# A change to a kernel

A Trainium2 kernel in raw Bass. Each change is traced through the code before it is run; then its result is given, and at the end why.

## The inputs

From the reference program:

~~~python
kernel_name = 'mk_gnn_resnorm_d4_gnn_r64_39b743'
~~~

The reference program's inputs, by name, type and shape:

~~~text
x: float32 [50000, 128]
src: int32 [25000]
dst: int32 [25000]
edge_weight: float32 [25000]
edge_weight1: float32 [25000, 1]
L0_gnn_W_edge: float32 [257, 128]
L0_gnn_b_edge: float32 [128]
L0_gnn_W_node: float32 [256, 128]
L0_gnn_b_node: float32 [128]
L1_gnn_q_w0: float32 [128, 128]
L1_gnn_q_b0: float32 [128]
L1_gnn_k_w0: float32 [128, 128]
L1_gnn_k_b0: float32 [128]
L1_gnn_v_w0: float32 [128, 128]
L1_gnn_v_b0: float32 [128]
L1_gnn_s_w0: float32 [128, 128]
L1_gnn_s_b0: float32 [128]
L1_gnn_q_w1: float32 [128, 128]
L1_gnn_q_b1: float32 [128]
L1_gnn_k_w1: float32 [128, 128]
L1_gnn_k_b1: float32 [128]
L1_gnn_v_w1: float32 [128, 128]
L1_gnn_v_b1: float32 [128]
L1_gnn_s_w1: float32 [128, 128]
L1_gnn_s_b1: float32 [128]
L2_gnn_W_l: float32 [128, 128]
L2_gnn_b_l: float32 [128]
L2_gnn_W_r: float32 [128, 128]
L2_gnn_b_r: float32 [128]
L2_gnn_W_e: float32 [1, 128]
L2_gnn_att: float32 [4, 32]
L2_gnn_bias: float32 [128]
L2_gnn_ln_w: float32 [128]
L2_gnn_ln_b: float32 [128]
L3_gnn_W: float32 [128, 128]
~~~

## The kernel

This version passes the check below. Parts that the changes do not touch are left out, as marked.

~~~python
from contextlib import ExitStack
import concourse.bass as bass
from concourse import mybir
from concourse.alu_op_type import AluOpType as ALU
F32 = mybir.dt.float32
BF16 = mybir.dt.bfloat16
I32 = mybir.dt.int32
U8 = mybir.dt.uint8
ACT = mybir.ActivationFunctionType
AX_X = mybir.AxisListType.X
P = 128
NODES, EDGES = 50000, 25000
TILE = 512
STEPS = 49
# ... lines 15 to 20 left out
EPS = 1e-5
# ... lines 22 to 29 left out
        self.slot = self.at(2)
        self.half = self.turn(2)
# ... lines 32 to 38 left out
    def tile(self, lag):
        t = Tile(self.i, self.c - lag)
        return None if isinstance(t.n, int) and not 0 <= t.n < STEPS else t
# ... lines 42 to 46 left out
def run_steps(lag, step):
    for c in range(STEPS + lag):
        step(Step(0, c))
def tiles_in_slot(s, slots=2):
    return (STEPS + slots - 1 - s) // slots
def wait(eng, sem, value):
    if not (isinstance(value, int) and value <= 0):
        eng.wait_ge(sem, value)
def quarters(ap):
    return [ap[:, P * j:P * (j + 1)] for j in range(TILE // P)]
def edge_index(columns, n, j):
    return bass.IndirectOffsetOnAxis(ap=columns[:, 4 * n + j:4 * n + j + 1], axis=0)
def by_row(ap):
    return ap.rearrange("p (j f) -> p j f", f=P)
def edge_rows(table, n):
    return table[bass.ds(NODE_ROWS + n * TILE, TILE), :].rearrange("(j p) f -> p j f", p=P)
def node_rows(table, n):
    return table[bass.ds(n * 2 * TILE, 2 * TILE), :].rearrange("(b p j) f -> p b (j f)", b=2, p=P)
# ... lines 65 to 72 left out
def setup(nc, io, h):
    with ExitStack() as ctx:
        ctx.enter_context(nc.cleanup_on_exit())
        sem = lambda name: nc.alloc_semaphore("i_" + name)
        sb = lambda name, shape, dt=F32: ctx.enter_context(nc.sbuf_tensor("i_" + name, shape, dt))
        bank = lambda name: ctx.enter_context(nc.psum_tensor("i_" + name, [P, TILE], F32))
        src_slots, past_slots = 6, 3
        dst_next, same, at_end = (sb(n, [P, COLS], I32) for n in ("dst_next", "same", "at_end"))
        here, prior = sb("here", [HALF, 2 * P], I32), sb("prior", [HALF, 2 * P], I32)
# ... lines 82 to 87 stand in the diff
        up_hi, up_hi_i, up_lo = sb("up_hi", [P, COLS]), sb("up_hi_i", [P, COLS], I32), sb("up_lo", [P, COLS])
# ... lines 89 to 101 left out
        turned_rows = sb("turned_rows", [P, COLS])
        psw, psm, psr, psc, psy = (bank(n) for n in ("psw", "psm", "psr", "psc", "psy"))
        psb = [bank(f"psb{k}") for k in range(2)]
        src_landed = [sem(f"src_landed{s}") for s in range(src_slots)]
# ... lines 106 to 117 stand in the diff
        n_index, n_loads = [0], [0]
        @block.sync
        def _(sp):
            for dst, src in ((h.src_i[:, :], io["src"]), (h.w["ident"][:, :], io["ident"]),
                             (h.dst_i[:, :], io["dst"]), (dst_next[:, :], io["dst_next"]),
# ... lines 123 to 159 left out
        def _(dve):
            links = [0]
            def link(ins):
                links[0] += 1
                ins.then_inc(chain, 1)
                dve.wait_ge(chain, links[0])
# ... lines 166 to 245 left out
            for k in range(2):
                link(nc.vector.tensor_tensor(h.b_vs[:, k:k + 1], h.col(f"v_b{k}"), h.col(f"s_b{k}"), ALU.add))
            link(nc.vector.tensor_tensor(h.w_lr[:, :], h.w["w_l"][:, :], h.w["w_r"][:, :], ALU.add))
            link(nc.vector.tensor_scalar(h.att_m[:, :], h.w["blocks4"][:, :], h.col("att"), None, ALU.mult))
            link(nc.vector.tensor_scalar(h.x01b_node[:, :], h.col("b_node"), 0.01, None, ALU.mult))
            link(nc.vector.tensor_scalar(h.x01b_edge[:, :], h.col("b_edge"), 0.01, None, ALU.mult))
# ... lines 252 to 257 stand in the diff
                part = slice(P * g, P * (g + 1))
                nc.vector.scalar_tensor_tensor(out=found[:, part], in0=unfound[:, part], scalar=carry_col[:, g:g + 1],
                                               in1=found[:, part], op0=ALU.mult, op1=ALU.add).then_inc(whole_ready, 1)
            dve.wait_ge(mean_ready, 1)
            link(nc.vector.tensor_scalar(rowm[:, 0:1], psm[:, 0:1], 1.0 / EDGES, None, ALU.mult))
# ... lines 263 to 268 stand in the diff
            link(nc.vector.tensor_copy(h.dst_row[:, :], psr[:, 0:COLS]))
        @block.tensor
        def _(pe):
            ident, one = h.w["ident"], ones[0:1, 0:1]
# ... lines 273 to 317 left out
                                           ident[0:HALF, 0:HALF], start=True, stop=True)
# ... lines 319 to 324 stand in the diff
# ... lines 325 to 394 left out
        sem = lambda name: nc.alloc_semaphore("e_" + name)
        sb = lambda name, shape, dt=F32: ctx.enter_context(nc.sbuf_tensor(name, shape, dt))
# ... lines 397 to 400 left out
        xn, nodeT = sb("xn", [P, 2, 2, TILE]), sb("nodeT", [P, 2, 2, TILE])
# ... lines 402 to 404 left out
        cen, sq = sb("cen", [P, cen_slots, 3, TILE]), sb("sq", [P, 3, TILE])
        var, lnv, rstd = sb("var", [P, 2, 12]), sb("lnv", [P, 12]), sb("rstd", [P, 2, 12])
        xo, xb = sb("xo", [P, 2, 3, TILE]), sb("xb", [P, 2, 2, TILE])
        psT, psZ, psY, psE = ps("psT", 2), ps("psZ", 1), ps("psY", 3), ps("psE", 2)
        node_landed, erow_landed, node_stored, edge_stored, xb_stored = [
            [sem(f"{n}{s}") for s in range(2)] for n in (
                "node_landed", "erow_landed", "node_stored", "edge_stored", "xb_stored")]
# ... lines 412 to 421 left out
            def step(t):
                n = t.tile(0).n
                pool.wait_ge(e_turned, n + 1)
                soon = n + ROW_SLOTS
                if soon < STEPS:
                    pool.wait_ge(h.xs0_landed[soon % ROW_SLOTS], 64 * (soon // ROW_SLOTS))
                    for j in range(4):
                        gather_src(pool, io, h, 4 * soon + j)
                for k in range(dst_rows_by(n), dst_rows_by(n + 1)):
                    pool.wait_ge(h.xd0_landed[k // 4 % EARLY_TILES], 64 * (k // 4 // EARLY_TILES))
                    gather_dst(pool, io, h, k)
# ... lines 433 to 439 left out
            def step(t):
                now, (g, a, b) = t.tile(0), t.group(4)
                if now:
                    s = now.slot
                    wait(sp, n_turned, now.n - 1)
                    sp.dma_start(xn[:, s, :, :], node_rows(x0, now.n)).then_inc(node_landed[s], 16)
                    wait(sp, z_ready, now.n - 1)
                    sp.dma_start(erow[0:1, s, :], io["ew"][:, bass.ds(now.n * TILE, TILE)]).then_inc(erow_landed[s], 16)
                store_group(sp, g, a, b, t, x1, xo, out_ready, node_stored, edge_stored)
                if g and a == 0:
                    sp.wait_ge(xb_ready, g.n + 1)
                    sp.dma_start(node_rows(io["x1b"], g.n), xb[:, g.slot, :, :]).then_inc(xb_stored[g.slot], 16)
# ... lines 452 to 462 left out
            def centred(dst, src):
                for o, x in zip(quarters(dst), quarters(src)):
                    ins = nc.tensor.matmul(o, x, h.w["center"][:, :], start=True, stop=True)
                return ins
# ... lines 467 to 631 left out
    for rows, columns, landed in ((xs, h.src_row, src_landed), (xd, h.dst_row, dst_landed)):
# ... lines 633 to 646 left out
        sem = lambda name: nc.alloc_semaphore(tag + name)
        sb = lambda name, shape, dt=F32: ctx.enter_context(nc.sbuf_tensor(tag + name, shape, dt))
        bank = lambda name: ctx.enter_context(nc.psum_tensor(tag + name, [P, TILE], F32))
        table, result = (io["x1"], io["h1"]) if layer == 0 else (io["h1"], io["x2"])
        w_q, w_k, w_v = (h.w[f"{k}{layer}"] for k in "qkv")
        w_s = h.w["s0"] if layer == 0 else h.s1c
        to_rows = h.w["ident"] if layer == 0 else h.w["center"]
# ... lines 654 to 662 left out
        xn, xnT = sb("xn", [P, 2, 2, TILE]), sb("xnT", [P, 2, 2, TILE])
# ... lines 664 to 667 left out
        lnd, rden, agg = (sb(n, [P, TILE]) for n in ("lnd", "rden", "agg"))
# ... lines 669 to 671 left out
        sq = sb("sq", [P, 3, TILE]) if layer else None
        var, lnv, rstd = sb("var", [P, 2, 12]), sb("lnv", [P, 12]), sb("rstd", [P, 2, 12])
        psT = [bank(f"psT{k}") for k in range(2)]
        psQ, psV, psA = bank("psQ"), bank("psV"), bank("psA")
        psE = [bank(f"psE{k}") for k in range(3)]
        far_landed, src_landed, dst_landed, node_landed, x1n_landed, x1e_landed, node_stored, edge_stored = [
            [sem(f"{n}{s}") for s in range(2)] for n in
            ("far_landed", "src_landed", "dst_landed", "node_landed", "x1n_landed", "x1e_landed", "node_stored",
             "edge_stored")]
# ... lines 681 to 697 left out
            def step(t):
                now = t.tile(0)
                if spread:
                    gather_rows(nc, pool, h, now, table, xs, src_landed, turned)
                else:
                    gather_pair(nc, pool, h, now, table, xs, xd, src_landed, dst_landed, turned, 4)
# ... lines 704 to 821 left out
            def step(t):
                now, last = t.tile(0), t.tile(1)
                if now:
                    s = now.slot
                    turn(0, now, xs[:, s, :], src_landed[s], 64 * (now.half + 1))
                    turn(1, now, xd[:, s, :], dst_landed[s], 64 * (now.half + 1))
                    pe.wait_ge(turned_sb, 4 * now.n + 2)
                    wait(pe, kq_ready, now.n)
                    nc.tensor.matmul(psQ[:, :], w_q[:, :], xdT[:, s, :], start=True, stop=True).then_inc(q_ready, 1)
                    turn(2, now, xn[:, s, 0, :], node_landed[s], 16 * (now.half + 1))
                    turn(3, now, xn[:, s, 1, :], node_landed[s], 16 * (now.half + 1))
                    pe.wait_ge(q_sb, now.n + 1)
                    nc.tensor.matmul(psQ[:, :], w_k[:, :], xsT[:, s, :], start=True, stop=True).then_inc(k_ready, 1)
                    values(now)
                    own_rows(now, 0)
                    own_rows(now, 1)
                    alike(now)
                if last:
                    edge_products(last)
# ... lines 841 to 1021 left out
def is_tile(n):
    return 0 <= n < STEPS
def layer2(nc, io, h):
    with ExitStack() as ctx:
        ctx.enter_context(nc.cleanup_on_exit())
        sem = lambda name: nc.alloc_semaphore("g_" + name)
        sb = lambda name, shape, dt=F32: ctx.enter_context(nc.sbuf_tensor("g_" + name, shape, dt))
        ps = lambda name, banks: ctx.enter_context(nc.psum_tensor("g_" + name, [P, banks, TILE], F32))
        table = io["x2"]
        lag, ring, runs = 11, 12, 7
        heads, chunks, chunk = 4, 32, 112
        ends = lag + STEPS + 3
        logits = nc.dram_tensor("logits", (runs, 2, heads, runs * TILE), F32, kind="Internal").ap()
        shares = nc.dram_tensor("shares", (runs, 3, heads, runs * TILE), F32, kind="Internal").ap()
# ... lines 1036 to 1042 stand in the diff
        low, z, zl, zsl = (sb(n, [P, TILE]) for n in ("low", "z", "zl", "zsl"))
# ... lines 1044 to 1054 stand in the diff
        reach_row = sb("reach_row", [1, runs, heads, chunks + 1])
# ... lines 1056 to 1058 left out
        drop, expo, both = sb("drop", [P, chunk]), sb("expo", [P, 3, chunk]), sb("both", [P, chunk])
# ... lines 1060 to 1064 left out
        psT, psP, psZ, psU, psA = ps("psT", 2), ps("psP", 2), ps("psZ", 2), ps("psU", 1), ps("psA", 1)
        src_landed, dst_landed, erow_landed, alike_stored, share_landed = [[sem(f"{n}{s}") for s in range(2)] for n in (
            "src_landed", "dst_landed", "erow_landed", "alike_stored", "share_landed")]
        node_landed, x2e_landed = [[sem(f"{n}{s}") for s in range(4)] for n in ("node_landed", "x2e_landed")]
# ... lines 1069 to 1105 stand in the diff
                sp.dma_start(far[chunks * k:chunks * (k + 1), :, :],
# ... lines 1107 to 1112 left out
            for c in range(ends):
# ... lines 1114 to 1116 left out
                if is_tile(e):
                    s, k = divmod(e, runs)
                    sp.wait_ge(shares_stored, 16 * (s + 1))
                    wait(sp, agg_ready, e - 1)
                    for head in range(heads):
                        sp.dma_start(share[chunks * head:chunks * (head + 1), e % 2, :, :],
# ... lines 1123 to 1132 stand in the diff
                    for i in range(2):
# ... lines 1134 to 1153 left out
            sp.wait_ge(node_stored, 16 * STEPS)
            sp.wait_ge(edge_stored, 16 * STEPS)
            sp.wait_ge(out_stored, 16 * STEPS)
        @block.tensor
        def _(pe):
            def turned_rows(dst, src):
# ... lines 1160 to 1168 stand in the diff
                pe.wait_ge(src_landed[n % 2], 64 * (n // 2 + 1))
                turned_rows(psT[:, 0, :], xd_xs[:, n % 2, 0, :])
                turned_rows(psT[:, 1, :], xd_xs[:, n % 2, 1, :]).then_inc(e_turned, 1)
            def rows_of(dst, columns):
# ... lines 1173 to 1181 left out
            for c in range(ends):
# ... lines 1183 to 1191 left out
                if last:
# ... lines 1193 to 1196 left out
                    wait(pe, m_cols, done)
                    done = (c - 1 - runs - 2) // runs + 1
                    wait(pe, d_cols, done)
                    nc.tensor.matmul(psA[0:36, 0, :], att_a[:, :], zl[:, :], start=True, stop=False)
                    nc.tensor.matmul(psA[0:36, 0, :], att_s[:, :], zsl[:, :], start=False, stop=True).then_inc(a_ready, 1)
                if is_tile(e0):
# ... lines 1203 to 1218 stand in the diff
                    pe.wait_ge(a_kept, min(c, STEPS))
                    rows_of(psA[:, 0, :], [m_here[:, chunk - 1:chunk]]).then_inc(m_rows, 1)
                s = run_at(c, runs + 2)
                if s is not None:
# ... lines 1223 to 1236 stand in the diff
                    nc.tensor.matmul(psZ[:, 0, :], h.w["w_r"][:, :], edgeT[:, c % 2, 0, :], start=True, stop=False)
# ... lines 1238 to 1242 left out
                if s is not None:
                    pe.wait_ge(m_lined, s + 1)
                    nc.tensor.matmul(psA[:, 0, P:P + 1], m_line[:, :], ones[:, :], start=True, stop=True).then_inc(m_cols, 1)
                s = run_at(c, runs + 2)
                if s is not None:
                    pe.wait_ge(d_lined, s + 1)
# ... lines 1249 to 1270 stand in the diff
                    ins.then_inc(y_ready, 1)
        @block.scalar
        def _(act):
            nc.scalar.preload_act_table_set(LN_EXP)
            def keep_edges(n):
                act.wait_ge(e_turned, n + 1)
# ... lines 1277 to 1280 left out
            for c in range(ends):
                now, last = is_tile(c), is_tile(c - 1)
                e0, e1, e2, e3 = (c - k - lag for k in range(4))
# ... lines 1284 to 1298 stand in the diff
                    wait(act, agg_ready, c - ring + 1)
                    nc.scalar.activation(values[:, c % ring, :, :], psZ[:, :, :], ACT.Identity,
                                         bias=h.col("b_l")).then_inc(v_kept, 1)
                if last:
                    act.wait_ge(a_ready, c)
# ... lines 1304 to 1307 left out
                if is_tile(e3):
                    act.wait_ge(var2_ready, e3 + 1)
                    wait(act, rstd2_ready, e3)
                    nc.scalar.activation(lnv2[:, 0:8], var2[:, 0:8], ACT.Ln, bias=h.eps4[:, :],
                                         scale=(1.0 + EPS / 4) / P)
                    nc.scalar.activation(lnv2[:, 8:20], var2[:, :], ACT.Ln, bias=h.eps[:, :],
                                         scale=1.0 / P).then_inc(lnv2_ready, 1)
                    act.wait_ge(lnv2_ready, e3 + 1)
                    wait(act, x3_ready, e3)
# ... lines 1317 to 1336 stand in the diff
                    for j in range(4):
                        ins = nc.scalar.activation(quarters(x4o[:, 0, :])[j], quarters(pre2[:, 0, :])[j], ACT.Copy,
                                                   scale=rstd2[:, j:j + 1])
                    ins.then_inc(x4a_ready, 1)
                if now:
                    act.wait_ge(zs_ready, c + 1)
                    wait(act, zsl_ready, c)
                    nc.scalar.activation(low[:, :], psZ[:, 1, :], ACT.Identity, bias=h.x2b_self[:, :],
                                         scale=0.2).then_inc(low_ready, 1)
# ... lines 1346 to 1351 left out
                if is_tile(e1):
                    act.wait_ge(var1_ready, e1 + 1)
                    wait(act, rstd1_ready, e1)
# ... lines 1355 to 1367 stand in the diff
            def link(ins):
                links[0] += 1
                ins.then_inc(chain, 1)
                dve.wait_ge(chain, links[0])
            def scaled(dst, src, factors, blocks, ready):
                scale = factors.rearrange("p (b o) -> p b o", o=1).to_broadcast([P, 4 * blocks, P])
                nc.vector.tensor_tensor(by_row(dst.rearrange("p b n -> p (b n)")),
                                        by_row(src.rearrange("p b n -> p (b n)")), scale, ALU.mult).then_inc(ready, 1)
# ... lines 1376 to 1455 left out
            for s in range(runs):
                nc.vector.tensor_copy(reach_row[:, s, :, 1:chunks + 1],
                                      psT[0:1, s // 4, P * (s % 4):P * (s % 4 + 1)].rearrange(
                                          "o (h c) -> o h c", h=heads)).then_inc(reach_kept, 1)
            dve.wait_ge(reach_kept, runs)
# ... lines 1461 to 1503 stand in the diff
# ... lines 1504 to 1506 left out
                if is_tile(e3):
                    dve.wait_ge(rstd2_ready, e3 + 1)
                    wait(dve, node_stored, 16 * e3)
                    wait(dve, edge_stored, 16 * e3)
                    scaled(x3o[:, :, :], pre2[:, :, :], rstd2[:, 8:20], 3, x3_ready)
# ... lines 1512 to 1518 stand in the diff
# ... lines 1519 to 1523 left out
                if is_tile(e2):
                    wait(dve, x3_ready, e2)
# ... lines 1526 to 1534 stand in the diff
                    wait(dve, zl_ready, c)
                    nc.vector.tensor_tensor(z[:, :], psZ[:, 0, :], values[:, c % ring, 0, :],
                                            ALU.add).then_inc(z_added, 1)
                    dve.wait_ge(low_ready, c + 1)
                    wait(dve, a_ready, c)
                    nc.vector.scalar_tensor_tensor(out=zsl[:, :], in0=psZ[:, 1, :], scalar=h.b_self[:, :],
                                                   in1=low[:, :], op0=ALU.add, op1=ALU.max).then_inc(zsl_ready, 1)
                    dve.wait_ge(z_added, c + 1)
                    nc.vector.scalar_tensor_tensor(out=zl[:, :], in0=z[:, :], scalar=0.2, in1=z[:, :],
# ... lines 1544 to 1551 stand in the diff
        sem = lambda name: nc.alloc_semaphore("f_" + name)
        sb = lambda name, shape, dt=F32: ctx.enter_context(nc.sbuf_tensor("f_" + name, shape, dt))
        bank = lambda name: ctx.enter_context(nc.psum_tensor("f_" + name, [P, TILE], F32))
        table = io["x3"]
# ... lines 1556 to 1559 left out
        pre, sq = sb("pre", [P, 2, TILE]), sb("sq", [P, TILE])
        var, lnv, rstd = sb("var", [P, 4]), sb("lnv", [P, 4]), sb("rstd", [P, 4])
        xo = sb("xo", [P, out_slots, TILE])
        psT, psY, psE = ([bank(f"{n}{k}") for k in range(2)] for n in ("psT", "psY", "psE"))
        src_landed, x3_landed, cont_landed = [[sem(f"{n}{s}") for s in range(in_slots)] for n in (
            "src_landed", "x3_landed", "cont_landed")]
# ... lines 1566 to 1573 left out
            def step(t):
                now, old = t.tile(0), t.tile(out_lag)
                if now:
                    s = now.at(in_slots)
                    wait(pool, src_landed[s], 64 * now.turn(in_slots))
                    wait(pool, turned, now.n - in_slots + 1)
                    for j in range(4):
                        pool.indirect_dma_start(out=quarters(xs[:, s, :])[j], out_offset=None, in_=table,
                                                in_offset=edge_index(h.src_row, now.n, j)).then_inc(src_landed[s], 16)
                if old:
                    s = old.at(out_slots)
                    wait(pool, scattered[s], 64 * old.turn(out_slots))
                    pool.wait_ge(out_ready, old.n + 1)
                    for j in range(4):
                        pool.indirect_dma_start(out=io["out"], out_offset=edge_index(h.end_i, old.n, j),
                                                in_=quarters(xo[:, s, :])[j],
                                                in_offset=None, bounds_check=NODE_ROWS - 1,
                                                oob_is_err=False).then_inc(scattered[s], 16)
# ... lines 1592 to 1596 left out
            def step(t):
                now = t.tile(0)
                s = now.at(in_slots)
                wait(sp, pre_ready, now.n - in_slots + 1)
                sp.dma_start(by_row(x3r[:, s, :]), edge_rows(table, now.n)).then_inc(x3_landed[s], 16)
                wait(sp, red_ready, now.n - in_slots + 1)
                sp.dma_start(cont[:, s, :], h.cont_flat[:, bass.ds(now.n * TILE, TILE)].to_broadcast([P, TILE])
                             ).then_inc(cont_landed[s], 16)
# ... lines 1605 to 1613 left out
                        ins = nc.tensor.matmul(o, x, h.w["center"][:, :], start=True, stop=True)
# ... lines 1615 to 1631 left out
            def step(t):
                last, old, oldest = t.tile(1), t.tile(2), t.tile(3)
                if last:
                    act.wait_ge(y_ready, last.n + 1)
                    wait(act, e_ready, last.n - 1)
                    nc.scalar.activation(reluT[:, last.slot, :], psY[last.slot][:, :], ACT.Relu).then_inc(relu_ready, 1)
                if oldest:
                    act.wait_ge(var_ready, oldest.n + 1)
                    wait(act, rstd_ready, oldest.n)
                    nc.scalar.activation(lnv[:, :], var[:, :], ACT.Ln, bias=h.eps[:, :],
                                         scale=1.0 / P).then_inc(lnv_ready, 1)
                    act.wait_ge(lnv_ready, oldest.n + 1)
                    wait(act, out_ready, oldest.n)
                    nc.scalar.activation(rstd[:, :], lnv[:, :], ACT.Exp, scale=-0.5).then_inc(rstd_ready, 1)
                if old:
                    act.wait_ge(pre_ready, old.n + 1)
                    wait(act, var_ready, old.n)
                    nc.scalar.activation(sq[:, :], pre[:, old.slot, :], ACT.Square).then_inc(sq_ready, 1)
# ... lines 1650 to 1683 left out
def build(nc, io):
    with ExitStack() as ctx:
        sb = lambda name, shape, dt=F32: ctx.enter_context(nc.sbuf_tensor(name, shape, dt))
# ... lines 1687 to 1689 left out
        h.col = lambda name: h.cols[:, names_of_columns().index(name):names_of_columns().index(name) + 1]
        square = lambda name: sb(name, [P, P])
        column = lambda name: sb(name, [P, 1])
        per_edge = lambda name: sb(name, [P, COLS], I32)
# ... lines 1694 to 1699 stand in the diff
# ... lines 1700 to 1703 left out
        h.ends, h.last_row = sb("ends", [P, COLS]), sb("last_row", [STEPS, 4], I32)
        io["x1b"] = nc.dram_tensor("table_x1b", (NODE_ROWS, P), F32, kind="Internal").ap()
# ... lines 1706 to 1708 left out
        with nc.sbuf_tensor("cont", [P, EDGE_ROWS], U8) as h.cont:
            with ExitStack() as early:
# ... lines 1711 to 1713 left out
                h.xd0_landed = [nc.alloc_semaphore(f"xd0_landed{s}") for s in range(EARLY_TILES)]
                h.xs0_landed = [nc.alloc_semaphore(f"xs0_landed{s}") for s in range(ROW_SLOTS)]
# ... lines 1716 to 1733 left out
    src = padded(a["src"], NODES).astype(np.int32)
    dst = padded(a["dst"], NODES).astype(np.int32)
# ... lines 1736 to 1784 left out
~~~

## The check

Each version is built for the chip and then run in the instruction-level simulator with its race detector on. The run must end, and the outputs must be finite and agree with the reference within bounds. A version can fail by a data race, a semaphore race, a deadlock, NaN or inf, wrong values, a read of memory that it has not written, or a refusal by the build. The simulator fills memory that was never written with NaN and refuses most reads of bytes that still belong to an earlier tile.

## Change 1, to the kernel above

~~~diff
--- before.py
+++ after.py
@@ -82,6 +82,7 @@
         goes_here, far_here = sb("goes_here", [HALF, 2 * P], U8), sb("far_here", [HALF, 2 * P], BF16)
         ew1, ewsum = sb("ew1", [P, COLS]), sb("ewsum", [P, 1])
         ones, rowm = sb("ones", [P, P]), sb("rowm", [P, 2])
+        centre_w, spread_b = sb("centre_w", [P, P]), sb("spread_b", [P, P])
         dst1 = sb("dst1", [P, COLS])
         src1, src1_rows = sb("src1", [P, COLS]), sb("src1_rows", [HALF, 2 * P])
         last_dst, step_up = sb("last_dst", [P, COLS + 1]), sb("step_up", [P, COLS])
@@ -106,12 +107,12 @@
         (indexed, loaded, numbered, chain, rows_zero, src1_ready, up_ready, masks_ready, masks_stored, conts_landed,
          src1_turned, src1_kept, src1_stored, firsts_ready, up_turned, tables_ready, past_ready, block_ready, hit_ready,
          place_ready, chunks_ready, chunk_ends, carry_ready, carry_cols, whole_ready, rows_turned, rows_kept,
-         rows_flipped, sum_ready, mean_ready) = map(sem, (
+         rows_flipped, sum_ready, mean_ready, norm_rows, norm_turned) = map(sem, (
              "indexed", "loaded", "numbered", "chain", "rows_zero", "src1_ready", "up_ready", "masks_ready",
              "masks_stored", "conts_landed", "src1_turned", "src1_kept", "src1_stored", "firsts_ready", "up_turned",
              "tables_ready", "past_ready", "block_ready", "hit_ready", "place_ready", "chunks_ready", "chunk_ends",
              "carry_ready", "carry_cols", "whole_ready", "rows_turned", "rows_kept", "rows_flipped", "sum_ready",
-             "mean_ready"))
+             "mean_ready", "norm_rows", "norm_turned"))
         block = ctx.enter_context(nc.Block())
         by_chunk = lambda flat: flat.rearrange("o (g b p) -> (o b) g p", g=2, p=P)
         chunk_rows = lambda x: x[:, :].rearrange("b (g p) -> b g p", g=2)
@@ -252,6 +253,8 @@
             link(nc.vector.tensor_tensor(h.blr[:, :], h.col("b_l"), h.col("b_r"), ALU.add))
             link(nc.vector.tensor_scalar(h.x2blr[:, :], h.blr[:, :], 0.2, None, ALU.mult))
             link(nc.vector.tensor_tensor(h.bl_out[:, :], h.col("b_l"), h.col("g_bias"), ALU.add))
+            nc.vector.tensor_scalar(centre_w[:, :], h.w["center"][:, :], h.col("ln_w"), None, ALU.mult).then_inc(norm_rows, 1)
+            nc.vector.tensor_scalar(spread_b[:, :], ones[:, :], h.col("ln_b"), None, ALU.mult).then_inc(norm_rows, 1)
             dve.wait_ge(carry_cols, 1)
             link(nc.vector.tensor_copy(carry_col[:, :], psc[0:HALF, 0:2]))
             for g in range(2):
@@ -263,6 +266,9 @@
             link(nc.vector.scalar_tensor_tensor(out=h.b_self[:, :], in0=rowm[:, 0:1], scalar=h.col("w_e"),
                                                 in1=h.blr[:, :], op0=ALU.mult, op1=ALU.add))
             link(nc.vector.tensor_scalar(h.x2b_self[:, :], h.b_self[:, :], 0.2, None, ALU.mult))
+            dve.wait_ge(norm_turned, 1)
+            link(nc.vector.tensor_copy(h.twice_centred[:, :], psm[:, P:2 * P]))
+            link(nc.vector.tensor_copy(h.ln_b_row[:, :], psm[:, 2 * P:3 * P]))
             dve.wait_ge(rows_turned, 1)
             nc.vector.tensor_copy(turned_rows[:, :], psy[:, 0:COLS]).then_inc(rows_kept, 1)
             dve.wait_ge(rows_flipped, 1)
@@ -319,6 +325,10 @@
             ins.then_inc(chunk_ends, 1)
             pe.wait_ge(sum_ready, 1)
             nc.tensor.matmul(psm[:, 0:1], ones[:, :], ewsum[:, :], start=True, stop=True).then_inc(mean_ready, 1)
+            pe.wait_ge(norm_rows, 2)
+            nc.tensor.matmul(psm[:, P:2 * P], h.w["center"][:, :], centre_w[:, :], start=True, stop=True)
+            nc.tensor.matmul(psm[:, 2 * P:3 * P], spread_b[:, :], h.w["center"][:, :],
+                             start=True, stop=True).then_inc(norm_turned, 1)
             pe.wait_ge(carry_ready, 1)
             for g in range(2):
                 ins = nc.tensor.matmul(psc[0:HALF, g:g + 1], carry[:, HALF * g:HALF * (g + 1)], one,
@@ -1036,7 +1046,7 @@
         by_chunk = lambda x, s: x[s].rearrange("i h (c j) -> (h c) i j", c=chunks)
         xd_xs = sb("xd_xs", [P, 2, 2, TILE])
         edgeT, nodeT = sb("edgeT", [P, 2, 2, TILE]), sb("nodeT", [P, 2, 2, TILE])
-        xn, x2e = sb("xn", [P, 4, 2, TILE]), sb("x2e", [P, 4, TILE])
+        rows = sb("rows", [P, 4, 3, TILE])
         erow = sb("erow", [P, 2, TILE])
         att_a, att_s = sb("att_a", [P, 36]), sb("att_s", [P, 36])
         values = sb("values", [P, ring, 2, TILE])
@@ -1044,11 +1054,10 @@
         alike = sb("alike", [36, 2, TILE])
         share = sb("share", [P, 2, 3, TILE])
         agg = sb("agg", [P, 2, TILE])
-        pre1, n1, pre2, sq, turns, x3o = (sb(n, [P, 3, TILE]) for n in ("pre1", "n1", "pre2", "sq", "turns", "x3o"))
-        sq1, sq2 = sq, sq
-        gn, ge, affT = turns[:, 0:2, :], turns[:, 2, :], turns
+        gx = sb("gx", [P, 2, 3, TILE])
+        pre2, sq1, sq2, x3o = (sb(n, [P, 3, TILE]) for n in ("pre2", "sq1", "sq2", "x3o"))
         x4o = sb("x4o", [P, 2, TILE])
-        var1, lnv1, rstd1 = (sb(n, [P, 12]) for n in ("var1", "lnv1", "rstd1"))
+        var1, lnv1, rstd1 = sb("var1", [P, 12]), sb("lnv1", [P, 12]), sb("rstd1", [P, 2, 12])
         var2, lnv2, rstd2 = sb("var2", [P, 12]), sb("lnv2", [P, 20]), sb("rstd2", [P, 20])
         far, reach = sb("far", [P, runs, chunk], BF16), sb("reach", [P, runs, chunk])
         zeros, ones = sb("zeros", [P, chunk]), sb("ones", [1, 1])
@@ -1069,37 +1078,43 @@
         run_stored = [sem(f"run_stored{s}") for s in range(2)]
         (far_landed, packed_landed, shares_stored, node_stored, edge_stored, out_stored, chain, zero_ready, att_ready,
          reach_ready, reach_turned, reach_kept, e_turned, n_turned, e_kept, n_kept, v_ready, v_kept, z_ready, z_added, zs_ready, low_ready,
-         zl_ready, zsl_ready, a_ready, a_kept, weighed, summed, agg_ready, y_ready, gn_ready, ge_ready, en_ready,
-         ee_ready, pre1n_ready, pre1e_ready, sq1_ready, var1_ready, lnv1_ready, rstd1_ready, n1_ready, n1n_turned,
-         n1e_turned, affn_ready, affe_ready, fn_ready, fe_ready, pre2n_ready, pre2e_ready, sq2_ready, var2_ready,
-         lnv2_ready, rstd2_ready, x3_ready, x4_ready, x4a_ready, top_done, m_rows, m_lined, m_cols, args_ready, exps_ready,
-         sums_done, d_rows, d_lined, d_cols, shares_ready) = map(sem, (
+         zl_ready, zsl_ready, a_ready, a_kept, weighed, summed, agg_ready, y_ready, gn_ready, ge_ready, xe_turned, gxn_ready, gxe_ready, en_ready,
+         ee_ready, sq1n_ready, sq1e_ready, var1_ready, lnv1_ready, rstd1_ready, fn_ready, fe_ready, scaled_n, scaled_e,
+         biased, pre2_ready, sq2_ready, var2_ready, lnv2_ready, rstd2_ready, x3_ready, x4_ready, x4a_ready, top_done,
+         m_rows, m_lined, m_cols, args_ready, exps_ready, sums_done, d_rows, d_lined, d_cols, shares_ready) = map(sem, (
              "far_landed", "packed_landed", "shares_stored", "node_stored", "edge_stored", "out_stored", "chain",
              "zero_ready", "att_ready", "reach_ready", "reach_turned", "reach_kept", "e_turned", "n_turned", "e_kept", "n_kept",
              "v_ready", "v_kept", "z_ready", "z_added", "zs_ready", "low_ready", "zl_ready", "zsl_ready", "a_ready", "a_kept",
-             "weighed", "summed", "agg_ready", "y_ready", "gn_ready", "ge_ready", "en_ready", "ee_ready",
-             "pre1n_ready", "pre1e_ready", "sq1_ready", "var1_ready", "lnv1_ready", "rstd1_ready", "n1_ready",
-             "n1n_turned", "n1e_turned", "affn_ready", "affe_ready", "fn_ready", "fe_ready", "pre2n_ready",
-             "pre2e_ready", "sq2_ready", "var2_ready", "lnv2_ready", "rstd2_ready", "x3_ready", "x4_ready", "x4a_ready",
-             "top_done", "m_rows", "m_lined", "m_cols", "args_ready", "exps_ready", "sums_done", "d_rows", "d_lined",
-             "d_cols", "shares_ready"))
+             "weighed", "summed", "agg_ready", "y_ready", "gn_ready", "ge_ready", "xe_turned", "gxn_ready", "gxe_ready",
+             "en_ready", "ee_ready", "sq1n_ready", "sq1e_ready", "var1_ready", "lnv1_ready", "rstd1_ready", "fn_ready",
+             "fe_ready", "scaled_n", "scaled_e", "biased", "pre2_ready", "sq2_ready", "var2_ready", "lnv2_ready",
+             "rstd2_ready", "x3_ready", "x4_ready", "x4a_ready", "top_done", "m_rows", "m_lined", "m_cols", "args_ready",
+             "exps_ready", "sums_done", "d_rows", "d_lined", "d_cols", "shares_ready"))
         block = ctx.enter_context(nc.Block())
         def run_at(c, behind):
             s, k = divmod(c - behind, runs)
             return s if k == 0 and 0 <= s < runs else None
         @block.gpsimd
         def _(pool):
-            def step(t):
-                now = t.tile(0)
-                s = now.slot
-                wait(pool, src_landed[s], 64 * now.half)
-                wait(pool, dst_landed[s], 64 * now.half)
-                wait(pool, e_turned, now.n - 1)
+            def gather(n):
+                s = n % 2
+                wait(pool, src_landed[s], 64 * (n // 2))
+                wait(pool, dst_landed[s], 64 * (n // 2))
+                wait(pool, e_turned, n - 1)
                 for k, columns, landed in ((0, h.dst_row, dst_landed), (1, h.src_row, src_landed)):
                     for j in range(4):
                         pool.indirect_dma_start(out=quarters(xd_xs[:, s, k, :])[j], out_offset=None, in_=table,
-                                                in_offset=edge_index(columns, now.n, j)).then_inc(landed[s], 16)
-            run_steps(0, step)
+                                                in_offset=edge_index(columns, n, j)).then_inc(landed[s], 16)
+            bias = h.ln_b_row[:, :].rearrange("p (o f) -> p o f", o=1).to_broadcast([P, 12, P])
+            for n in range(ends):
+                if is_tile(n):
+                    gather(n)
+                e = n - 2 - lag
+                if is_tile(e):
+                    pool.wait_ge(n_turned, e + 1)
+                    pool.wait_ge(xe_turned, e + 1)
+                    x = by_row(rows[:, e % 4, :, :].rearrange("p b n -> p (b n)"))
+                    nc.gpsimd.tensor_tensor(x, x, bias, ALU.add).then_inc(biased, 1)
         @block.sync
         def _(sp):
             for k in range(heads):
@@ -1123,10 +1138,9 @@
                                      shares[s, :, head:head + 1, k * TILE:(k + 1) * TILE].rearrange("i o n -> o i n")
                                      .to_broadcast([chunks, 3, TILE])).then_inc(share_landed[e % 2], 16)
                 if is_tile(e):
-                    wait(sp, pre2n_ready, e - 3)
-                    sp.dma_start(xn[:, e % 4, :, :], node_rows(table, e)).then_inc(node_landed[e % 4], 16)
-                    wait(sp, pre2e_ready, e - 3)
-                    sp.dma_start(by_row(x2e[:, e % 4, :]), edge_rows(table, e)).then_inc(x2e_landed[e % 4], 16)
+                    wait(sp, pre2_ready, e - 3)
+                    sp.dma_start(rows[:, e % 4, 0:2, :], node_rows(table, e)).then_inc(node_landed[e % 4], 16)
+                    sp.dma_start(by_row(rows[:, e % 4, 2, :]), edge_rows(table, e)).then_inc(x2e_landed[e % 4], 16)
                 if is_tile(c - 1):
                     s, k = divmod(c - 1, runs)
                     sp.wait_ge(a_kept, c)
@@ -1160,9 +1174,9 @@
                 for o, x in zip(quarters(dst), quarters(src)):
                     ins = nc.tensor.transpose(o, x, h.w["ident"][:, :])
                 return ins
-            def centred(dst, src):
+            def to_rows(dst, src, by):
                 for o, x in zip(quarters(dst), quarters(src)):
-                    ins = nc.tensor.matmul(o, x, h.w["center"][:, :], start=True, stop=True)
+                    ins = nc.tensor.matmul(o, x, by[:, :], start=True, stop=True)
                 return ins
             def turn_edges(n):
                 pe.wait_ge(dst_landed[n % 2], 64 * (n // 2 + 1))
@@ -1203,16 +1217,18 @@
                     pe.wait_ge(node_landed[e0 % 4], 16 * (e0 // 4 + 1))
                     wait(pe, e_kept, min(c + 1, STEPS))
                     for k in range(2):
-                        ins = turned_rows(psT[:, k, :], xn[:, e0 % 4, k, :])
+                        ins = turned_rows(psT[:, k, :], rows[:, e0 % 4, k, :])
                     ins.then_inc(n_turned, 1)
                 if is_tile(e1):
-                    pe.wait_ge(gn_ready, e1 + 1)
+                    pe.wait_ge(x2e_landed[e1 % 4], 16 * (e1 // 4 + 1))
+                    wait(pe, scaled_e, e1 - 1)
+                    turned_rows(psU[:, 0, :], rows[:, e1 % 4, 2, :]).then_inc(xe_turned, 1)
+                    pe.wait_ge(gxn_ready, e1 + 1)
                     for k in range(2):
-                        ins = centred(psP[:, k, :], gn[:, k, :])
+                        ins = to_rows(psP[:, k, :], gx[:, e1 % 2, k, :], h.w["center"])
                     ins.then_inc(en_ready, 1)
-                    pe.wait_ge(ge_ready, e1 + 1)
-                    wait(pe, pre2e_ready, e1 - 1)
-                    centred(psU[:, 0, :], ge[:, :]).then_inc(ee_ready, 1)
+                    pe.wait_ge(gxe_ready, e1 + 1)
+                    to_rows(psU[:, 0, :], gx[:, e1 % 2, 2, :], h.w["center"]).then_inc(ee_ready, 1)
                 s = run_at(c, runs + 1)
                 if s is not None:
                     pe.wait_ge(top_done, s + 1)
@@ -1223,14 +1239,6 @@
                     pe.wait_ge(sums_done, s + 1)
                     pe.wait_ge(a_kept, min(c, STEPS))
                     rows_of(psA[:, 0, :], [c_here[:, chunk - 1:chunk], d_here[:, chunk - 1:chunk]]).then_inc(d_rows, 1)
-                if is_tile(e2):
-                    pe.wait_ge(n1_ready, e2 + 1)
-                    pe.wait_ge(n_kept, min(e0 + 1, STEPS))
-                    for k in range(2):
-                        ins = turned_rows(psT[:, k, :], n1[:, k, :])
-                    ins.then_inc(n1n_turned, 1)
-                    pe.wait_ge(pre1e_ready, min(e1 + 1, STEPS))
-                    turned_rows(psU[:, 0, :], n1[:, 2, :]).then_inc(n1e_turned, 1)
                 if now:
                     pe.wait_ge(v_kept, c + 1)
                     pe.wait_ge(erow_landed[c % 2], 16 * (c // 2 + 1))
@@ -1249,22 +1257,20 @@
                     nc.tensor.matmul(psA[:, 0, 2 * P:2 * P + 1], d_line[:, :], ones[:, :],
                                      start=True, stop=True).then_inc(d_cols, 1)
                 if is_tile(e2):
-                    pe.wait_ge(affn_ready, e2 + 1)
-                    pe.wait_ge(pre1n_ready, min(e1 + 1, STEPS))
+                    pe.wait_ge(sq1n_ready, min(e1 + 1, STEPS))
                     for k in range(2):
-                        ins = centred(psP[:, k, :], affT[:, k, :])
+                        ins = to_rows(psP[:, k, :], gx[:, e2 % 2, k, :], h.twice_centred)
                     ins.then_inc(fn_ready, 1)
-                    pe.wait_ge(affe_ready, e2 + 1)
-                    centred(psU[:, 0, :], affT[:, 2, :]).then_inc(fe_ready, 1)
+                    pe.wait_ge(sq1e_ready, min(e1 + 1, STEPS))
+                    to_rows(psU[:, 0, :], gx[:, e2 % 2, 2, :], h.twice_centred).then_inc(fe_ready, 1)
                 if is_tile(c + 1):
                     pe.wait_ge(e_kept, c + 1)
                     wait(pe, n_kept, e0 + 1)
-                    wait(pe, affn_ready, e2 + 1)
                     turn_edges(c + 1)
                 if is_tile(e0):
                     pe.wait_ge(n_kept, e0 + 1)
-                    wait(pe, pre1n_ready, e1 + 1)
-                    wait(pe, pre2n_ready, e2 + 1)
+                    wait(pe, sq1n_ready, e1 + 1)
+                    wait(pe, scaled_n, e2 + 1)
                     for k in range(2):
                         ins = nc.tensor.matmul(psP[:, k, :], h.w["w_l"][:, :], nodeT[:, e0 % 2, k, :],
                                                start=True, stop=True)
@@ -1284,15 +1290,21 @@
                 if is_tile(e1):
                     act.wait_ge(y_ready, e1 + 1)
                     wait(act, fn_ready, e1 - 1)
-                    nc.scalar.activation(gn[:, :, :], psP[:, :, :], ACT.Gelu, bias=h.bl_out[:, :],
+                    nc.scalar.activation(gx[:, e1 % 2, 0:2, :], psP[:, :, :], ACT.Gelu, bias=h.bl_out[:, :],
                                          scale=1.0 / (1.0 + DEN_EPS)).then_inc(gn_ready, 1)
                 if is_tile(e1):
                     act.wait_ge(agg_ready, e1 + 1)
                     wait(act, fe_ready, e1 - 1)
-                    nc.scalar.activation(ge[:, :], agg[:, e1 % 2, :], ACT.Gelu, bias=h.col("g_bias")).then_inc(ge_ready, 1)
+                    nc.scalar.activation(gx[:, e1 % 2, 2, :], agg[:, e1 % 2, :], ACT.Gelu,
+                                         bias=h.col("g_bias")).then_inc(ge_ready, 1)
+                if is_tile(e3):
+                    act.wait_ge(pre2_ready, e3 + 1)
+                    wait(act, var2_ready, e3)
+                    nc.scalar.activation(sq2[:, :, :], pre2[:, :, :], ACT.Square).then_inc(sq2_ready, 1)
                 if is_tile(e0):
                     act.wait_ge(n_turned, e0 + 1)
                     wait(act, y_ready, e0 - 1)
+                    wait(act, gxn_ready, e0 - 1)
                     nc.scalar.activation(nodeT[:, e0 % 2, :, :], psT[:, :, :], ACT.Copy).then_inc(n_kept, 1)
                 if now:
                     act.wait_ge(v_ready, c + 1)
@@ -1317,20 +1329,12 @@
                     wait(act, x4_ready, e3)
                     wait(act, x4a_ready, e3)
                     nc.scalar.activation(rstd2[:, :], lnv2[:, :], ACT.Exp, scale=-0.5).then_inc(rstd2_ready, 1)
-                if is_tile(e2):
-                    act.wait_ge(n1n_turned, e2 + 1)
-                    wait(act, en_ready, min(e1 + 1, STEPS))
-                    nc.scalar.activation(affT[:, 0:2, :], psT[:, :, :], ACT.Identity, bias=h.col("ln_b"),
-                                         scale=h.col("ln_w")).then_inc(affn_ready, 1)
-                    act.wait_ge(n1e_turned, e2 + 1)
-                    wait(act, ee_ready, min(e1 + 1, STEPS))
-                    nc.scalar.activation(affT[:, 2, :], psU[:, 0, :], ACT.Identity, bias=h.col("ln_b"),
-                                         scale=h.col("ln_w")).then_inc(affe_ready, 1)
                 if is_tile(e1):
-                    act.wait_ge(pre1n_ready, e1 + 1)
-                    act.wait_ge(pre1e_ready, e1 + 1)
-                    wait(act, var2_ready, e1 - 1)
-                    nc.scalar.activation(sq1[:, :, :], pre1[:, :, :], ACT.Square).then_inc(sq1_ready, 1)
+                    act.wait_ge(en_ready, e1 + 1)
+                    wait(act, var1_ready, e1)
+                    nc.scalar.activation(sq1[:, 0:2, :], psP[:, :, :], ACT.Square).then_inc(sq1n_ready, 1)
+                    act.wait_ge(ee_ready, e1 + 1)
+                    nc.scalar.activation(sq1[:, 2, :], psU[:, 0, :], ACT.Square).then_inc(sq1e_ready, 1)
                 if is_tile(e3):
                     act.wait_ge(rstd2_ready, e3 + 1)
                     wait(act, out_stored, 16 * e3)
@@ -1355,13 +1359,8 @@
                     nc.scalar.activation(lnv1[:, :], var1[:, :], ACT.Ln, bias=h.eps[:, :],
                                          scale=1.0 / P).then_inc(lnv1_ready, 1)
                     act.wait_ge(lnv1_ready, e1 + 1)
-                    wait(act, n1_ready, e1)
-                    nc.scalar.activation(rstd1[:, :], lnv1[:, :], ACT.Exp, scale=-0.5).then_inc(rstd1_ready, 1)
-                if is_tile(e2):
-                    act.wait_ge(pre2n_ready, e2 + 1)
-                    act.wait_ge(pre2e_ready, e2 + 1)
-                    act.wait_ge(var1_ready, min(e2 + 2, STEPS))
-                    nc.scalar.activation(sq2[:, :, :], pre2[:, :, :], ACT.Square).then_inc(sq2_ready, 1)
+                    wait(act, scaled_e, e1 - 1)
+                    nc.scalar.activation(rstd1[:, e1 % 2, :], lnv1[:, :], ACT.Exp, scale=-0.5).then_inc(rstd1_ready, 1)
         @block.vector
         def _(dve):
             links = [0]
@@ -1461,43 +1460,37 @@
             for c in range(ends):
                 now = is_tile(c)
                 e0, e1, e2, e3 = (c - k - lag for k in range(4))
-                if is_tile(e2):
-                    dve.wait_ge(rstd1_ready, e2 + 1)
-                    wait(dve, n1n_turned, e2)
-                    wait(dve, n1e_turned, e2)
-                    scaled(n1[:, :, :], pre1[:, :, :], rstd1[:, :], 3, n1_ready)
+                if is_tile(e0):
+                    v = values[:, e0 % ring, :, :]
+                    dve.wait_ge(share_landed[e0 % 2], 64 * (e0 // 2 + 1))
+                    nc.vector.tensor_tensor(v, v, share[:, e0 % 2, 1:3, :], ALU.mult).then_inc(weighed, 1)
+                    dve.wait_ge(weighed, e0 + 1)
+                    nc.vector.tensor_tensor(v[:, 0, :], v[:, 0, :], v[:, 1, :], ALU.add).then_inc(summed, 1)
+                if is_tile(e1):
+                    dve.wait_ge(gn_ready, e1 + 1)
+                    dve.wait_ge(n_kept, e1 + 1)
+                    nc.vector.tensor_tensor(gx[:, e1 % 2, 0:2, :], gx[:, e1 % 2, 0:2, :], nodeT[:, e1 % 2, :, :],
+                                            ALU.add).then_inc(gxn_ready, 1)
+                    dve.wait_ge(ge_ready, e1 + 1)
+                    dve.wait_ge(xe_turned, e1 + 1)
+                    nc.vector.tensor_tensor(gx[:, e1 % 2, 2, :], gx[:, e1 % 2, 2, :], psU[:, 0, :],
+                                            ALU.add).then_inc(gxe_ready, 1)
                 if is_tile(e3):
                     dve.wait_ge(sq2_ready, e3 + 1)
                     wait(dve, lnv2_ready, e3)
                     sums(var2, sq2, var2_ready)
+                if is_tile(e0):
+                    dve.wait_ge(summed, e0 + 1)
+                    wait(dve, ge_ready, e0 - 1)
+                    nc.vector.tensor_tensor_scan(agg[:, e0 % 2, :], share[:, e0 % 2, 0, :], v[:, 0, :],
+                                                 0.0 if e0 == 0 else agg[:, 1 - e0 % 2, TILE - 1:TILE],
+                                                 ALU.mult, ALU.add).then_inc(agg_ready, 1)
                 s = run_at(c, runs + 1)
                 if s is not None:
                     running_maximum(s)
                 s = run_at(c, runs + 2)
                 if s is not None:
                     running_sum(s)
-                if is_tile(e0):
-                    v = values[:, e0 % ring, :, :]
-                    dve.wait_ge(share_landed[e0 % 2], 64 * (e0 // 2 + 1))
-                    nc.vector.tensor_tensor(v, v, share[:, e0 % 2, 1:3, :], ALU.mult).then_inc(weighed, 1)
-                    dve.wait_ge(weighed, e0 + 1)
-                    nc.vector.tensor_tensor(v[:, 0, :], v[:, 0, :], v[:, 1, :], ALU.add).then_inc(summed, 1)
-                    dve.wait_ge(summed, e0 + 1)
-                    wait(dve, ge_ready, e0 - 1)
-                    nc.vector.tensor_tensor_scan(agg[:, e0 % 2, :], share[:, e0 % 2, 0, :], v[:, 0, :],
-                                                 0.0 if e0 == 0 else agg[:, 1 - e0 % 2, TILE - 1:TILE],
-                                                 ALU.mult, ALU.add).then_inc(agg_ready, 1)
-                if is_tile(e1):
-                    wait(dve, n1_ready, e1)
-                    wait(dve, sq1_ready, e1)
-                    dve.wait_ge(en_ready, e1 + 1)
-                    dve.wait_ge(node_landed[e1 % 4], 16 * (e1 // 4 + 1))
-                    nc.vector.tensor_tensor(pre1[:, 0:2, :], psP[:, :, :], xn[:, e1 % 4, :, :],
-                                            ALU.add).then_inc(pre1n_ready, 1)
-                    dve.wait_ge(ee_ready, e1 + 1)
-                    dve.wait_ge(x2e_landed[e1 % 4], 16 * (e1 // 4 + 1))
-                    nc.vector.tensor_tensor(pre1[:, 2, :], psU[:, 0, :], x2e[:, e1 % 4, :],
-                                            ALU.add).then_inc(pre1e_ready, 1)
                 s = run_at(c, runs + 1)
                 if s is not None:
                     maximum_between_chunks(s)
@@ -1512,7 +1505,8 @@
                     wait(dve, out_stored, 16 * e3)
                     scaled(x4o[:, 1:2, :], pre2[:, 1:2, :], rstd2[:, 4:8], 1, x4_ready)
                 if is_tile(e1):
-                    dve.wait_ge(sq1_ready, e1 + 1)
+                    dve.wait_ge(sq1n_ready, e1 + 1)
+                    dve.wait_ge(sq1e_ready, e1 + 1)
                     wait(dve, lnv1_ready, e1)
                     sums(var1, sq1, var1_ready)
                 s = run_at(c, runs + 1)
@@ -1526,9 +1520,9 @@
                     wait(dve, x4_ready, e2)
                     wait(dve, x4a_ready, e2)
                     wait(dve, sq2_ready, e2)
+                    dve.wait_ge(rstd1_ready, e2 + 1)
                     dve.wait_ge(fn_ready, e2 + 1)
-                    nc.vector.tensor_tensor(pre2[:, 0:2, :], psP[:, :, :], xn[:, e2 % 4, :, :],
-                                            ALU.add).then_inc(pre2n_ready, 1)
+                    scaled(pre2[:, 0:2, :], psP[:, :, :], rstd1[:, e2 % 2, 0:8], 2, scaled_n)
                 if now:
                     dve.wait_ge(z_ready, c + 1)
                     dve.wait_ge(v_kept, c + 1)
@@ -1544,8 +1538,12 @@
                                                    op0=ALU.mult, op1=ALU.max).then_inc(zl_ready, 1)
                 if is_tile(e2):
                     dve.wait_ge(fe_ready, e2 + 1)
-                    nc.vector.tensor_tensor(pre2[:, 2, :], psU[:, 0, :], x2e[:, e2 % 4, :],
-                                            ALU.add).then_inc(pre2e_ready, 1)
+                    scaled(pre2[:, 2:3, :], psU[:, :, :], rstd1[:, e2 % 2, 8:12], 1, scaled_e)
+                    dve.wait_ge(biased, e2 + 1)
+                    dve.wait_ge(scaled_n, e2 + 1)
+                    dve.wait_ge(scaled_e, e2 + 1)
+                    nc.vector.tensor_tensor(pre2[:, :, :], pre2[:, :, :], rows[:, e2 % 4, :, :],
+                                            ALU.add).then_inc(pre2_ready, 1)
 def layer3(nc, io, h):
     with ExitStack() as ctx:
         ctx.enter_context(nc.cleanup_on_exit())
@@ -1694,6 +1692,7 @@
         h.s1c, h.w_lr, h.att_m = square("s1c"), square("w_lr"), square("att_m")
         h.s_b0, h.s_b1c = square("s_b0"), square("s_b1c")
         h.w_edge_row, h.w_e_row = square("w_edge_row"), square("w_e_row")
+        h.twice_centred, h.ln_b_row = square("twice_centred"), square("ln_b_row")
         h.b_vs = sb("b_vs", [P, 2])
         h.x01b_node, h.x01b_edge = column("x01b_node"), column("x01b_edge")
         h.blr, h.x2blr, h.bl_out = column("blr"), column("x2blr"), column("bl_out")
~~~

### Trace

1. The diff in order.
- Setup: adds SBUF `centre_w`, `spread_b` and semaphores `norm_rows`, `norm_turned`. DVE makes two scaled squares, PE writes bank `psm` columns P:3P, and DVE copies them to `h.twice_centred`, `h.ln_b_row`.
- Layer 2 buffers: `xn`+`x2e` become `rows`; `gx` has two slots; `sq1`/`sq2` are split; `pre1`, `n1`, `turns` go; `rstd1` has two slots.
- Semaphores: ten names go and nine come.
- Pool: the gather loop runs over `ends` and adds `ln_b_row` into `rows`.
- SP: loads `rows` behind `pre2_ready`.
- PE: the edge rows turn into `psU`, centring reads `gx`, and the `n1` turn goes. The second product reads `gx` with `h.twice_centred`.
- ACT: gelu goes to `gx`; Squares read `psP`/`psU`; `affT` goes.
- DVE: adds into `gx`, scales PSUM by `rstd1`, then adds `rows`.
- `build`: two more squares.

2. Setup. Does the DVE read of `psm[:, 0:1]` meet PE's new writes in that bank? PE issues both norm products before the carry products. DVE passes `dve.wait_ge(carry_cols, 1)` before its `psm` reads. The Trainium skill's tensor engine page says matmuls complete in program order, so `carry_cols` also covers the norm products. DVE raises `norm_rows` to 2 before waiting on `carry_cols`, so no cycle shows there. Where `center` and `ones` are first filled is left out.

3. Algebra. `center.T @ (ln_w * center)` is C·W·C, and `spread_b.T @ center` repeats b·C in each row. The old chain was C applied to (w·n1 + b) with n1 = rstd·pre1, which equals rstd·(gx·C·W·C) + b·C. Adding x before centring gives the same result if the `x2` rows are already centred. Layer 1 takes `to_rows` from `h.w["center"]`, which agrees. Both tuples list the semaphore names in the same order.

4. Space. `rows` is 24576 bytes per partition, as `xn`+`x2e` were (16384+8192). Six [3,512] tiles made 36864; `gx` 12288 plus four at 6144 makes 36864. `rstd1` adds 48 bytes and the two squares add 1024. The total cannot be formed from the printed lines, and the growth is small.

5. Pool add. Is the in-place fp32 add legal, and is it ordered? Both operands are SBUF, viewed as [P,12,128]. It waits for `n_turned` and `xe_turned` at e+1, so PE, which waited for both landings, has finished reading. DVE waits `biased` at e2+1 before its final add. SP reloads slot e%4 after `pre2_ready` ≥ e-3, which is tile e-4 done. Pool trip n needs the PE turn of trip n-1, while gather n+1 serves `turn_edges` in PE trip n. No cycle comes of it. The last bias is e=48 at n=61, inside `ends`=63.

6. `gx`, `nodeT`, `rstd1`, `pre2`. Gelu of e1 waits `fn_ready` ≥ e1-1, so tile e1-2 has been read. `nodeT` is rewritten after `gxn_ready` ≥ e0-1. `rstd1[e1%2]` waits `scaled_e` ≥ e1-1. `pre2` is rewritten after `x3_ready`, `x4_ready`, `x4a_ready` and `sq2_ready` ≥ e2. `sq1` waits `var1_ready` ≥ e1 and `sq2` waits `var2_ready` ≥ e3. All the reuse distances match.

7. Deadlock in a middle trip, c=30 (e0=19, e1=18, e2=17). PE turns nodes 19, then edges 18 with `scaled_e` ≥ 17, raised in DVE trip 29. DVE adds to `gx` 18 after gelu 18 and `n_kept` ≥ 19, both available. PE centres, ACT squares, PE issues fn 17, DVE scales 17, PE issues y 19. Every edge goes forward.

8. `psP` in the steady state. Its uses in trip c are gelu(e1), en(e1), Square(e1), fn(e2), scaled(e2), y(e0). Before y, PE has `wait(pe, scaled_n, e2 + 1)`. Before the next en it has `gxn_ready`, which follows gelu's read. At c=30 the bank pair is protected. The guard on fn's reader sits inside `if is_tile(e0)`, though, so the tail needs its own run.

9. Tail, c=60: e0=49 is no tile, e1=48, e2=47. PE writes en 48, waits `sq1n_ready` ≥ 49 and writes fn 47 to `psP`; it waits `sq1e_ready` ≥ 49 and writes fe 47 to `psU`. The y block and its `scaled_n` wait are skipped. `turn_edges` is skipped too, since c+1=61.

10. c=61: e0=50 and e1=49 are no tiles, e2=48. What does PE wait for before fn 48? `pe.wait_ge(sq1n_ready, min(e1 + 1, STEPS))` is a wait for 49, already met in trip 60. The e0, e1, now and last blocks are all off. `run_at(61, 8)` has remainder 4 and `run_at(61, 9)` has remainder 3, so neither fires. PE can therefore write fn 48 into `psP` straight after trip 60.

11. The reader of fn 47 is DVE in trip 60: `scaled(pre2[:, 0:2, :], psP[:, :, :], rstd1[...], 2, scaled_n)`. It waits for `fn_ready` ≥ 48 and `rstd1_ready` ≥ 48. Nothing printed makes PE wait for `scaled_n` ≥ 48 before fn 48. DVE must also go through `var1` sums and other work before this read, so PE is likely to get there first. The write and the read meet in both `psP` banks.

12. Could ACT carry the order? Square 48 precedes and does not follow scaled 47. ACT's lnv1/rstd1 of 48 wait `scaled_e` ≥ 47, which is tile 46, and PE waits on neither. The old code had `n1_ready` ≥ e2+1 and `affn_ready` ≥ e2+1. DVE made n1 48 at the top of trip 61, after its add for 47. Both waits left with the removed block.

13. `psU` is the same: fe 48 waits only `sq1e_ready` ≥ 49, while DVE's `scaled(pre2[:, 2:3, :], psU[:, :, :], ...)` for 47 needs only `fe_ready` ≥ 48. PE's `scaled_e` wait is in the e1 block, which is off at c=61. The Trainium skill's PSUM page says a TensorE write and a VectorE read of one bank and quadrant at once is a collision, and that it is not arbitrated.

14. PE lines 1183 to 1191 are left out. They stand before `if last:`, and no printed line there gives a tail wait.

15. Weighing. The loop body is balanced until `is_tile(e0)` and `is_tile(e1)` turn false. At c=61 the last fn and fe products overwrite `psP` and `psU` with no order against DVE's reads of tile 47. No printed cycle stops the run before that. The race detector should report the unordered pair before any comparison of values. The forecast is a data race.

Verdict before the run: it fails with a data race (chance of passing: 7 in 100).

### Result

The version failed with a data race.

~~~text
PsumBankConflict: PSUM bank conflict (core 0): DVE READ(g_psP) and the earlier PE WRITE(g_psP) both use PSUM bank 2, partitions 0-31, and nothing orders them: the earlier instruction is PE instruction #8679 and engine DVE is only synchronized with PE instructions through #8671.
Prior Instruction I-32317 :  PE Matmult out=[dt.float32@g_psP_set+384:[[1024, 128], [1, 128]]] in=[dt.float32@twice_centred_set:[[128, 128], [1, 128]], dt.float32@g_gx_set+384:[[3072, 128], [1, 128]]] start_tensor_calc=True stop_tensor_calc=True tile_size=(128, 128) tile_position=(0, 0) 
Current Instruction I-37572 : DVE TensorTensor wait:S[g_fn_ready]>=48 out=[dt.float32@g_pre2_set:[[1536, 128], [1, 1024]]] in=[dt.float32@g_psP_set:[[1024, 128], [1, 1024]], dt.float32@g_rstd1_set+12:[[24, 128], [1, 8], [0, 128]]] op=AluOpType.mult  update:S[g_scaled_n]++1
~~~

## Trying a fix

Steps 10 and 11 found this fault. DVE's `fn_ready` >= 48 read is tile 47's; PE #8679 is fourth in `fn` 48, past #8671 by four `fe` 47 products and four of its own. PE needs `scaled_n` before `fn`, and `scaled_e` before `fe` (step 13).

~~~diff
--- before.py
+++ after.py
@@ -1259,8 +1259,10 @@
                 if is_tile(e2):
                     pe.wait_ge(sq1n_ready, min(e1 + 1, STEPS))
+                    wait(pe, scaled_n, e2)
                     for k in range(2):
                         ins = to_rows(psP[:, k, :], gx[:, e2 % 2, k, :], h.twice_centred)
                     ins.then_inc(fn_ready, 1)
                     pe.wait_ge(sq1e_ready, min(e1 + 1, STEPS))
+                    wait(pe, scaled_e, e2)
                     to_rows(psU[:, 0, :], gx[:, e2 % 2, 2, :], h.twice_centred).then_inc(fe_ready, 1)
                 if is_tile(c + 1):
~~~

At c=61 both waits ask for 48, which DVE raises in trip 60 from `fn` 47, `fe` 47 and `biased` 47, none of them behind PE's trip 61. In a full trip the same counts were already awaited by the previous y block and by the `xe_turned` block, so no cycle arises. No memory is added. The remaining risk is a second fault that the first one hid, such as wrong values or something in lines left out. Chance of passing: 88 in 100.

The patched version passed the check.

The pass confirms that the two waits close the reported race; it ran on no chip. The two waits were not run apart, so the run does not show that the `psU` one was needed. No part of the change is lost, only the overlap of tile 48's products with tile 47's reads.

That `scaled_n` and `scaled_e` come from `biased` is false: `dve.wait_ge(biased, e2 + 1)` follows both. The split from #8671 is likely, not printed.

## Why change 1 failed

The deciding rule, in the message and on the Trainium skill's PSUM page, is that a TensorE write and a VectorE read of one bank and quadrant must be ordered. Before the change, `n1_ready` gave that order, since DVE raised it after its add for the previous tile.

That page says the chip does not arbitrate, so a chip is exposed too: a collision, or tile 48's product read as tile 47's (not run).

The trace in hindsight. The forecast of the trace was right. Steps 9 to 11 decided it by running the tail, where `run_at(61, 8)` and `run_at(61, 9)` add no wait. Step 12 rightly names the lost protection, `n1_ready` ≥ 49. Its last sentence is false in one detail: only PE's `n1_ready` wait stood in the removed block, while `wait(pe, affn_ready, e2 + 1)` was deleted ahead of `turn_edges(c + 1)` and `pe.wait_ge(affn_ready, e2 + 1)` from the second product's block, both of which stay. The forecast does not rest on that detail. Step 14 left unprinted PE lines open; the message settles for `psP` that they hold no ordering. Step 2 rests partly on the unprinted increment of `carry_cols`; the patched version ran through the setup products without complaint. The `psU` pair of step 13 is not named by the message; the patched version orders it with `wait(pe, scaled_e, e2)`.

To carry over. When a pipeline change removes a block whose waits also kept a PSUM bank's writer behind its reader, trace the drain trips: for each write to that bank that still runs, check that some wait that also still runs orders it after the last read. A guard under a false tile condition gives no order, and a wait capped by `min(..., STEPS)` that was already met adds none.
